# A change to a kernel

A Trainium2 kernel in raw Bass. Each change is traced through the code before it is run; then its result is given, and at the end why.

## The inputs

The reference program's inputs, by name, type and shape:

~~~text
x: float32 [2, 512, 1024]
ctx_4096: float32 [2, 1024, 1024]
L0_attn_Wqkv: float32 [1024, 768]
L0_attn_bqkv: float32 [768]
L0_attn_Wo: float32 [256, 1024]
L0_attn_bo: float32 [1024]
L0_xattn_x1_scale: float32 [1]
L0_xattn_x1_zp: float32 [1]
L0_xattn_x2_scale: float32 [1]
L0_xattn_x2_zp: float32 [1]
L0_ffn_c1_w: float32 [16, 1024]
L0_ffn_c2_w: float32 [3584, 16]
L0_ffn_w1: float32 [3584, 1024]
L0_ffn_w2t: float32 [3584, 1024]
~~~

## The kernel

This version passes the check below. Parts that the changes do not touch are left out, as marked.

~~~python
from contextlib import ExitStack
import concourse.bass as bass
from concourse import mybir
P = 128
F32 = mybir.dt.float32
F32R = mybir.dt.float32r
BF16 = mybir.dt.bfloat16
ALU = mybir.AluOpType
ACT = mybir.ActivationFunctionType
AX = mybir.AxisListType
KB = 1024
BANK = 512
U1_BANK = 4
# ... lines 14 to 20 stand in the diff
def job_order():
    both = lambda kind, a: [(kind, a, 0), (kind, a, 1)]
    jobs = both("T1", 0) + both("T1", 1) + both("T1", 2) + [("V", 0, 0)] + both("T1", 3)
    jobs += [("V", 0, 1), ("Q", 0, 0), ("R", 0), ("Q", 0, 1), ("R", 1), ("Q", 0, 2), ("Q", 0, 3), ("V", 1, 0)]
# ... lines 25 to 41 left out
PLAIN = 2
FIRST_ORDER = [(0, 0), (1, 0), (0, 1), (1, 1)]
PLAIN_ORDER = [(0, 1), (1, 1), (0, 0), (1, 0)]
FAST_ORDER = [(0, 0), (1, 1), (0, 1), (1, 0)]
C_BANK = {(0, 0): 4, (0, 1): 2, (1, 1): 1, (1, 0): 0}
FIRST_C_BANK = {(0, 0): 5, (1, 0): 0, (0, 1): 2, (1, 1): 1}
# ... lines 48 to 53 stand in the diff
def nth(*job):
    return JOBS.index(job)
def last_in(b):
# ... lines 57 to 59 left out
def nth_chain(rnd, t):
    return next(n for n, (r, first, count) in enumerate(CHAINS) if r == rnd and first <= t < first + count)
def decoder_layer(nc, x_in, xT_in, ctx_in, wqkv, bqk, bv, wo, bo, s1, z1, s2, z2, c1, c2, w1, w2, out):
    D = x_in.shape[2]
    NT = x_in.shape[0]
    NB = 2
    TB = NT // NB
    KD = D // P
    HD = wqkv.shape[3]
    DC = HD // P
    RANK = c1.shape[2]
    SLOTS = P // RANK
    BLK = 64
    NG = c2.shape[0]
# ... lines 74 to 79 stand in the diff
    def at(name, kb, shape, dt):
        t = nc.alloc_sbuf_tensor_at(name, shape, dt, offset=base + int(kb * KB))
        size = 2 if dt == BF16 else 4
        for d in shape[1:]:
            size *= d
        assert base + int(kb * KB) + size <= nc.sbuf_usable_end, name
        return t
    x = at("x", 0, [P, NT, D], F32)
    xT_hi = [at(f"xT_hi{b}", 32 + 32 * b, [P, KD, SB], F32R) for b in range(NB)]
    xT_lo = [at(f"xT_lo{b}", 48 + 32 * b, [P, KD, SB], F32R) for b in range(NB)]
    xT_raw = at("xT_raw", 80, [P, KD, SB], F32)
# ... lines 91 to 93 left out
    q_hi, q_lo, k_hi, k_lo, v_hi, v_lo = (
        [at(f"{n}{b}", 144 + 24 * b + 4 * i, [P, TB, HD] if n[0] == "v" else [P, DC, SB], F32R) for b in range(NB)]
# ... lines 96 to 117 left out
    H = KD // 2
    T_hi = {n: at(f"T{n}_hi", 96 + 16 * i, [P, H, SB], F32R) for i, n in enumerate((1, 2, 4))}
    T_lo = {n: at(f"T{n}_lo", 104 + 16 * i, [P, H, SB], F32R) for i, n in enumerate((1, 2, 4))}
    h_hi = at("h_hi", 144, [P, GJ, NT * P], F32R)
    h_lo = at("h_lo", 152, [P, GJ, NT * P], F32R)
    w2_hi = at("w2_hi", 160, [P, GJ, D], F32R)
    w2_lo = at("w2_lo", 168, [P, GJ, D], F32R)
    lo_r11, lo_r12, lo_r21, lo_r22, cut_tmp, lo_A11, lo_S1, slot0, slot1, slot2 = (
        at(n, 176 + 2 * i, [P, H, P], F32R) for i, n in enumerate((
            "lo_r11", "lo_r12", "lo_r21", "lo_r22", "cut_tmp", "lo_A11", "lo_S1", "slot0", "slot1", "slot2")))
    r11, r12, r21, r22, tmp = (at(n, 176 + 2 * i, [P, H, P], F32) for i, n in enumerate((
        "r11", "r12", "r21", "r22", "tmp")))
    raws = (r11, r12, r21, r22)
    T_raw = {n: at(f"T{n}_raw", 104 + 16 * i, [P, H, SB], F32) for i, n in enumerate((1, 2, 4))}
    T_raw[3] = at("T3_raw", 80, [P, H, SB], F32)
    T3_part = at("T3_part", 64, [P, H, SB], F32)
# ... lines 134 to 139 stand in the diff
    bo_b = at("bo_b", 200, [P, D], F32)
    bv_b = at("bv_b", 204, [P, HD], F32)
    smalls = [206.0]
    def small(name, shape, dt):
        t = at(name, smalls[0], shape, dt)
        size = 2 if dt == BF16 else 4
        for d in shape[1:]:
            size *= d
        smalls[0] += (size + 31) // 32 * 32 / KB
# ... lines 149 to 155 stand in the diff
    order = small("order", [P, BLK], BF16)
    stats = small("stats", [P, NT, 12], F32)
    sdev = small("sdev", [P, NT], F32)
    mv = small("mv", [P, NT, 2], F32)
    rstd = small("rstd", [P, NT], F32)
    nmr = small("nmr", [P, NT], F32)
# ... lines 162 to 164 left out
    smax = small("smax", [P, NT], F32)
    nbias = small("nbias", [P, NT], F32)
    qmul = small("qmul", [P, NT], F32)
    qadd = small("qadd", [P, NT], F32)
    psum_row = small("psum_row", [P, NT], F32)
    q1_sum = small("q1_sum", [P, NT], F32)
# ... lines 171 to 176 left out
    with ExitStack() as ctx:
        banks = ctx.enter_context(nc.psum_tensor("bank", [P, 8 * BANK], F32))
        bank = [banks[:, i * BANK:(i + 1) * BANK] for i in range(8)]
# ... lines 180 to 184 left out
        q1T_bank = bank[7][:, :].bitcast(BF16)
        def sem(name):
            return ctx.enter_context(nc.semaphore(name))
        x_loaded = [sem(f"x_loaded{t}") for t in range(NT)]
# ... lines 189 to 196 left out
        r_loaded = [sem(f"r_loaded{i}") for i in range(4)]
        w2_loaded = [sem(f"w2_loaded{j}") for j in range(2)]
        stored = sem("stored")
# ... lines 200 to 205 stand in the diff
        hi_done = sem("hi_done")
        bank_free = sem("bank_free")
        vec = sem("vec")
# ... lines 209 to 234 left out
        q1T_done = sem("q1T_done")
# ... lines 236 to 249 left out
        comb_done = sem("comb_done")
        w2_hi_done = sem("w2_hi_done")
        w2_lo_done = sem("w2_lo_done")
# ... lines 253 to 259 stand in the diff
        pick_ready = sem("pick_ready")
        prod_done = sem("prod_done")
        p1_copied = sem("p1_copied")
        sum_done = sem("sum_done")
        hid_done = sem("hid_done")
        h_hi_done = sem("h_hi_done")
# ... lines 266 to 268 left out
        def job_bank(*job):
            return bank[nth(*job) % RING]
# ... lines 271 to 274 left out
        def token_pair(p, h):
            return (slice(None), slice(4 * h, 4 * h + 4), slice(2 * p * P, 2 * (p + 1) * P))
        def on_act(rnd, t):
            return rnd == 2 or rnd == 1 and t < TB
        def nth_var(rnd, t):
            return t if rnd == 1 else TB + t
        def value_halves(b, i):
# ... lines 282 to 288 stand in the diff
            return (g - PLAIN) * 7 + 4 * PLAIN
        def fast(g, per, n):
            return (g - PLAIN) * per + (n + 1)
        def summed(g, name):
            return fast(g, len(SUMS), SUMS.index(name))
        def c_order(g):
            if isinstance(g, int) and g < PLAIN:
                return PLAIN_ORDER if g else FIRST_ORDER
            return FAST_ORDER
        def tile_order(g):
            first = isinstance(g, int) and g == 0
            return list(range(NT)) if first else list(range(TB, NT)) + list(range(TB))
        def c_bank(g, r, b):
            first = isinstance(g, int) and g == 0
            return (FIRST_C_BANK if first else C_BANK)[r, b]
        def pair_order(g):
            swapped = isinstance(g, int) and 0 < g < PLAIN
            return (2, 3, 0, 1) if swapped else (0, 1, 2, 3)
        def unit_banks(g):
            return FIRST_BANKS if isinstance(g, int) and g == 0 else UNIT_BANKS
        def last_unit_on(g, b):
            return max(p for p in range(NU) if unit_banks(g)[p] == b)
        def xT_block(a, b):
            return xT_hi[b][:, H * a:H * a + H, :], xT_lo[b][:, H * a:H * a + H, :]
        B11, B12, B21, B22 = xT_block(0, 0), xT_block(0, 1), xT_block(1, 0), xT_block(1, 1)
# ... lines 314 to 320 stand in the diff
            def load_x(*tiles):
                for t in tiles:
                    sp.dma_start(x[:, t, :], x_in[t]).then_inc(x_loaded[t], 16)
            def load_W(i, *halves):
                for h in halves:
                    k = slice(h * KD // 2, (h + 1) * KD // 2)
                    sp.dma_start(W_raw[:, i, k, :], wqkv[i][:, k, :]).then_inc(W_loaded[i][h], 16)
# ... lines 328 to 331 left out
            for dst, src in ((bqk_s[:, :], bqk), (bv_b[:, :], bv.partition_broadcast(P)),
                             (bo_b[:, :], bo.partition_broadcast(P))):
                sp.dma_start(dst, src).then_inc(bias_loaded, 16)
# ... lines 335 to 337 left out
            sp.dma_start(xT_raw[:, :, :], xT_in).then_inc(xT_loaded, 16)
            for i, src in enumerate((s1, z1, s2, z2)):
                sp.dma_start(qp[:, i:i + 1], src.partition_broadcast(P)).then_inc(qp_loaded, 16)
            sp.wait_ge(mm_done, nth("Q", 0, 3) + 1)
            for i in range(NB * KD):
                if i >= 4:
                    sp.wait_ge(q2_done, i - 3)
                sp.dma_start(ctx_slot[i % 4], ctx_in[i]).then_inc(ctx_loaded[i % 4], 16)
            def load_r(g, i):
                r, a = divmod(i, 2)
                sp.dma_start(raws[i][:, :, :].rearrange("p k m -> p (k m)"),
                             w1[g * GJ + r][:, a * BANK:(a + 1) * BANK]).then_inc(r_loaded[i], 16)
            def load_w2(g, j):
                sp.dma_start(w2_raw[:, j, :], w2[g * GJ + j]).then_inc(w2_loaded[j], 16)
            def load_c2(g):
                for i in range(SLOTS):
                    sp.dma_start(c2_raw[RANK * i:RANK * (i + 1), :], c2[g]).then_inc(c2_loaded, 16)
            sp.wait_ge(mm_done, nth("V", 1, 1) + 1)
            sp.dma_start(c1_raw[:, :, :], c1).then_inc(c1_loaded, 16)
            sp.wait_ge(mm_done, nth("O", 1, 1) + 1)
            for i in range(4):
                load_r(0, i)
            for j in range(GJ):
                load_w2(0, j)
            sp.wait_ge(mm_done, nth("CB", 1, 1) + 1)
# ... lines 363 to 379 stand in the diff
                t = tile_order(NG - 1)[p // 2]
                sp.wait_ge(unit_added, (NG - 1) * NU + p + 1)
                sp.dma_start(out[t], x[:, t, :]).then_inc(stored, 16)
            t = tile_order(NG - 1)[NT - 1]
            for n in range(2):
                c = slice(n * BANK, (n + 1) * BANK)
                sp.wait_ge(unit_added, (NG - 1) * NU + NU - 1 + n)
                sp.dma_start(out[t][:, c], x[:, t, c]).then_inc(stored, 16)
            sp.wait_ge(stored, 16 * (NT + 1))
        @block.gpsimd
        def _(pool):
            nc.gpsimd.memset(id_f[:, :], 0.0).then_inc(ident_zeroed, 1)
            pool.wait_ge(ident_zeroed, 1)
            nc.gpsimd.affine_select(out=id_f[:, :], in_=id_f[:, :], compare_op=ALU.not_equal, fill=1.0,
                                    base=0, pattern=[[-1, P]], channel_multiplier=1).then_inc(ident_ready, 1)
            for n, i in enumerate(W_ORDER):
                for h in range(2):
# ... lines 397 to 401 left out
                    nc.gpsimd.tensor_tensor(W_lo[:, i, k, :], W_raw[:, i, k, :], W_hi[:, i, k, :].bitcast(F32),
                                            ALU.subtract).then_inc(W_lo_done, 1)
            pool.wait_ge(bias_loaded, 48)
            def add_bo(*tiles):
                for t in tiles:
# ... lines 407 to 410 left out
                    nc.gpsimd.tensor_tensor(x[:, t, :], x[:, t, :], bo_b[:, :], ALU.add).then_inc(bo_added, 1)
            def lo_xT(p):
                for h in range(2):
                    pool.wait_ge(xT_hi_done, 2 * p + h + 1)
                    at_pair = token_pair(p, h)
                    nc.gpsimd.tensor_tensor(xT_lo[1][at_pair], xT_raw[at_pair], xT_hi[1][at_pair].bitcast(F32),
                                            ALU.subtract).then_inc(xT_lo_done, 1)
# ... lines 418 to 422 left out
            def add_q2(b, i):
                if i == 1:
                    if b == 0:
                        pool.wait_ge(bo_added, NT)
# ... lines 427 to 431 left out
                add = q2_sum[b][:, :].bitcast(F32) if i > 1 else q2[b][:, 0, :]
                nc.gpsimd.tensor_tensor(q2_sum[b][:, :], add, q2[b][:, i, :],
                                        ALU.add).then_inc(q2_summed if i == KD - 1 else summing, 1)
            def cut_Wo():
                pool.wait_ge(Wo_hi_done, 1)
                nc.gpsimd.tensor_tensor(Wo_lo[:, :, :], Wo_raw[:, :, :], Wo_hi[:, :, :].bitcast(F32),
                                        ALU.subtract).then_inc(Wo_lo_done, 1)
            def convert_ctx(*tiles):
                for i in tiles:
# ... lines 441 to 443 left out
                    nc.gpsimd.tensor_scalar(q2[i // KD][:, i % KD, :], ctx_slot[i % 4], -(ROUND + CENTRE), 1.0,
                                            ALU.add, ALU.mult).then_inc(q2_done, 1)
# ... lines 446 to 463 left out
            nc.gpsimd.tensor_tensor(odd, c1_wide.to_broadcast([P, KD, SLOTS // 2, RANK]), odd.bitcast(F32),
                                    ALU.subtract).then_inc(c1_done, 1)
            for i in range(1, KD):
                add_q2(1, i)
            def add_corr(t):
                pool.wait_ge(normed, TB + t + 1)
                pool.wait_ge(bank_free, nth("CB", t // TB, 1) + 1)
                nc.gpsimd.tensor_tensor(x[:, t, :], x[:, t, :], corr[:, t // TB, :], ALU.add).then_inc(corr_added, 1)
            def norm3(t):
# ... lines 473 to 475 left out
                nc.gpsimd.tensor_scalar(xn3[t % 4][:, :], x[:, t, :], rstd[:, t:t + 1], nmr[:, t:t + 1], ALU.mult,
                                        ALU.add).then_inc(normed3, 1)
            def lo_A(g, i, raw, hi, lo):
                pool.wait_ge(A_hi_done, cuts_before(g) + (i + 1))
                nc.gpsimd.tensor_tensor(lo[:, :, :], raw[:, :, :], hi[:, :, :].bitcast(F32), ALU.subtract).then_inc(A_lo_done, 1)
            def lo_w2(g, j):
                pool.wait_ge(w2_hi_done, g * GJ + (j + 1))
                nc.gpsimd.tensor_tensor(w2_lo[:, j, :], w2_raw[:, j, :], w2_hi[:, j, :].bitcast(F32), ALU.subtract).then_inc(w2_lo_done, 1)
# ... lines 484 to 486 left out
            def T_step(dst, a, b, op, half):
                k = slice(2 * half, 2 * half + 2)
                a, b = (v[:, k, :].bitcast(F32) for v in (a, b))
                nc.gpsimd.tensor_tensor(dst[:, k, :], a, b, op).then_inc(T_summing, 1)
# ... lines 491 to 496 left out
            def sum_T2(half):
                T_step(T_raw[2], B22[0], T_raw[1], ALU.subtract, half)
                T_step(T_raw[2], T_raw[2], B22[1], ALU.add, half)
            def sum_T4(half):
                T_step(T_raw[4], B21[0], T_raw[2], ALU.subtract, half)
                T_step(T_raw[4], T_raw[4], B21[1], ALU.add, half)
            def sum_T3(half):
                T_step(T3_part, B22[0], B12[0], ALU.subtract, half)
                T_step(T3_part, T3_part, B22[1], ALU.add, half)
                T_step(T_raw[3], T3_part, B12[1], ALU.subtract, half)
            def lo_T(n, half):
                pool.wait_ge(T_hi_done, 2 * (1, 2, 4, 3).index(n) + half + 1)
                k = slice(2 * half, 2 * half + 2)
                nc.gpsimd.tensor_tensor(T_lo[n][:, k, :], T_raw[n][:, k, :], T_hi[n][:, k, :].bitcast(F32),
                                        ALU.subtract).then_inc(T_lo_done, 1)
            plain_lo(0, 0)
# ... lines 513 to 519 stand in the diff
                plain_lo(0, i)
            for t in range(6, NT):
                norm3(t)
            lo_w2(0, 0)
            lo_w2(0, 1)
            pool.wait_ge(bank_free, NJ)
            pool.wait_ge(mm_done, nth("XA", NT - 1, 1) + 1)
# ... lines 527 to 537 left out
            lo_w2(1, 0)
            lo_w2(1, 1)
            lo_T(2, 0)
            lo_T(2, 1)
            pool.wait_ge(hid_done, 4 * (PLAIN - 1) + 2)
# ... lines 543 to 545 left out
            lo_T(4, 1)
            lo_T(3, 0)
            lo_T(3, 1)
# ... lines 549 to 554 stand in the diff
                combine(g, 0, tmp, r21, r22, ALU.add)
                lo_A(g, 0, r11, slot0, lo_A11)
                lo_A(g, 1, tmp, slot1, lo_S1)
                combine(g, 1, tmp, tmp, r11, ALU.subtract)
                combine(g, 2, r21, r11, r21, ALU.subtract)
                pool.wait_ge(r_loaded[1], g * 16 + 16)
# ... lines 561 to 571 stand in the diff
                n = nth_chain(rnd, t)
                s = slice(t, t + CHAINS[n][2])
                if on_act(rnd, t):
                    act.wait_ge(var_done, nth_var(rnd, s.stop - 1) + 1)
                else:
                    act.wait_ge(mv_done, s.stop if rnd == 0 else NT + s.stop - TB)
# ... lines 578 to 586 left out
            def norm(rnd, t):
# ... lines 588 to 594 left out
                dst = xn[:, t % 2, :]
                mul, add = (qmul, qadd) if rnd == 1 else (rstd, nmr)
# ... lines 597 to 617 left out
            def hi_Q(b, c):
# ... lines 619 to 621 left out
                dst = (q_hi if c < DC else k_hi)[b]
                nc.scalar.activation(dst[:, c % DC, :], job_bank("Q", b, c)[:, :], ACT.Identity,
                                     bias=bqk_s[:, c:c + 1], scale=1.0).then_inc(hi_done, 1)
            def hi_V(b, i):
# ... lines 626 to 628 left out
                if (b, i) == (0, 0):
                    for s, pv in enumerate(value_halves(0, 0)):
                        last = nc.scalar.activation(v_hi[0][:, s, :], pv, ACT.Copy)
                    last.then_inc(hi_done, 1)
# ... lines 633 to 657 left out
            def copy_q1T(t):
                act.wait_ge(q1T_done, t + 1)
# ... lines 660 to 663 left out
            def centre_q1(t):
# ... lines 665 to 669 left out
                if t >= 4:
                    act.wait_ge(q1T_done, t - 3)
# ... lines 672 to 675 left out
            def plain_hi(g, i):
                if i == 0:
                    if g == 0:
                        act.wait_ge(mm_done, nth("O", 1, 1) + 1)
                    else:
                        act.wait_ge(hid_done, 4 * g)
                act.wait_ge(r_loaded[i], 16 * g + 16)
                hi_A(g, i, raws[i], (slot0, slot1, slot2, cut_tmp)[i])
            def hi_w2(g, j):
                act.wait_ge(w2_loaded[j], g * 16 + 16)
                if isinstance(g, int) and g == 0:
                    act.wait_ge(mm_done, nth("XA", NT - 1, 1) + 1)
                nc.scalar.activation(w2_hi[:, j, :], w2_raw[:, j, :], ACT.Copy).then_inc(w2_hi_done, 1)
            def hi_T_sum(n, half):
                act.wait_ge(T_summing, {1: 3, 2: 8, 4: 12, 3: 17}[n] + {1: 3, 2: 2, 4: 2, 3: 3}[n] * half)
# ... lines 691 to 697 stand in the diff
                    act.wait_ge(mm_done, nth("U", 0) + 1)
                else:
                    act.wait_ge(u1_done, 1)
                nc.scalar.activation(u_stack[:, b * SB:(b + 1) * SB], u_bank[b][:, :], ACT.Copy).then_inc(u_hi_done, 1)
            def hi_h(g, r, b):
                if isinstance(g, int) and g < PLAIN:
                    act.wait_ge(hid_done, 4 * g + c_order(g).index((r, b)) + 1)
                else:
                    act.wait_ge(sum_done, summed(g, f"c{r + 1}{b + 1}"))
                nc.scalar.activation(h_hi[:, r, b * SB:(b + 1) * SB], bank[c_bank(g, r, b)][:, :],
                                     ACT.Relu).then_inc(h_hi_done, 1)
            def both(f, *a):
                f(*a, 0)
                f(*a, 1)
            act.wait_ge(eps_ready, 1)
# ... lines 713 to 838 left out
            act.wait_ge(score_done, PAIRS)
# ... lines 840 to 847 left out
            hi_w2(1, 0)
            hi_w2(1, 1)
# ... lines 850 to 852 left out
            with act.Fori(PLAIN, NG) as g:
                act.wait_ge(hid_done, g * 4)
                act.wait_ge(r_loaded[0], g * 16 + 16)
                hi_A(g, 0, r11, slot0)
                act.wait_ge(comb_done, fast(g, 4, 0))
                hi_A(g, 1, tmp, slot1)
                act.wait_ge(comb_done, fast(g, 4, 1))
                hi_A(g, 2, tmp, slot2)
# ... lines 861 to 874 stand in the diff
                for c in FAST_ORDER[1:]:
                    hi_h(g, *c)
        @block.vector
        def _(dve):
# ... lines 879 to 892 left out
            def mean_of(rnd, kind, t):
                dve.wait_ge(bank_free, nth(kind, t, 1) + 1)
                nc.vector.tensor_scalar(mean32[rnd][:, t:t + 1], row_sum[rnd][:, t:t + 1], -1.0 / (32 * D), None,
                                        ALU.mult).then_inc(mean_ready, 1)
            def norm_scale(rnd, t):
# ... lines 898 to 907 left out
                if rnd == 1:
                    nc.vector.tensor_scalar(qmul[:, s], rstd_ps[:, s], inv1, None, ALU.mult)
                    link(nc.vector.scalar_tensor_tensor(nmr_ps[:, s], mean, minus, rstd_ps[:, s], ALU.mult, ALU.mult))
                    nc.vector.tensor_scalar(qadd[:, s], nmr_ps[:, s], inv1, qp[:, 1:2], ALU.mult,
                                            ALU.add).then_inc(rstd_ready, 1)
                else:
                    nc.vector.reciprocal(rstd[:, s], root[:, s])
                    nc.vector.scalar_tensor_tensor(nmr[:, s], mean, minus, rstd_ps[:, s], ALU.mult,
                                                   ALU.mult).then_inc(rstd_ready, 1)
# ... lines 917 to 924 left out
            def norm_xT(p):
# ... lines 926 to 929 left out
                for h in range(2):
                    part = xT_raw[token_pair(p, h)]
                    link(nc.vector.tensor_tensor(part, part, scale, ALU.mult))
                    last = nc.vector.tensor_tensor(part, part, shift, ALU.add)
                    if h == 0:
                        last.then_inc(xT_normed, 1)
# ... lines 936 to 942 left out
            def lo_V(b, i):
                dve.wait_ge(mm_done, nth("V", b, i) + 1)
                if (b, i) == (0, 0):
                    for pv in value_halves(0, 0):
                        last = nc.vector.tensor_tensor(pv, pv, bv_b[:, :], ALU.add)
                    last.then_inc(vbias_added, 1)
                    dve.wait_ge(hi_done, nth_hi("V", 0, 0) + 1)
                    for s, pv in enumerate(value_halves(0, 0)):
                        last = nc.vector.tensor_tensor(v_lo[0][:, s, :], pv, v_hi[0][:, s, :].bitcast(F32), ALU.subtract)
# ... lines 952 to 954 left out
                nc.vector.tensor_tensor(
                    pv, pv, bv_b[:, :].rearrange("p (o d) -> p o d", o=1).to_broadcast([P, 2, HD]),
                    ALU.add).then_inc(vbias_added, 1)
# ... lines 958 to 960 left out
            def maxima(b):
                for i in range(TB):
# ... lines 963 to 965 left out
                    nc.vector.tensor_scalar(nbias[:, n:n + 1], smax[:, n:n + 1], -SCALE, None,
                                            ALU.mult).then_inc(nbias_ready, 1)
# ... lines 968 to 982 left out
            def add_WO(t):
                dve.wait_ge(bo_added, t + 1)
                dve.wait_ge(mm_done, nth("WO", t, 1) + 1)
                if on_act(1, t):
                    nc.vector.scalar_tensor_tensor(x[:, t, :], job_pair("WO", t), pinv[:, t:t + 1], x[:, t, :], ALU.mult,
                                                   ALU.add, accum_out=row_sum[1][:, t:t + 1]).then_inc(bank_free, 2)
                    mean_of(1, "WO", t)
                else:
                    nc.vector.scalar_tensor_tensor(x[:, t, :], job_pair("WO", t), pinv[:, t:t + 1], x[:, t, :], ALU.mult,
                                                   ALU.add).then_inc(bank_free, 2)
            def round_ctx(i):
                r = ctx_slot[i % 4]
                dve.wait_ge(ctx_scaled, i + 1)
                nc.vector.tensor_scalar(r, r, QMAX, ROUND, ALU.min, ALU.add).then_inc(ctx_rounded, 1)
            def round_q1(t):
                r = xn[:, t % 2, :]
                dve.wait_ge(normed, TB + t + 1)
                nc.vector.tensor_scalar(r, r, QMAX, ROUND, ALU.min, ALU.add).then_inc(q1_rounded, 1)
# ... lines 1001 to 1005 left out
            def row_biases():
                dve.wait_ge(q1_done, NT)
                nc.vector.tensor_scalar(rowbias[:, :], q1_sum[:, :], rb_mul, rb_add, ALU.mult,
                                        ALU.add).then_inc(rowbias_ready, 1)
# ... lines 1010 to 1025 left out
            def cut_c2(g, off=0):
                dve.wait_ge(c2_loaded, g * (16 * SLOTS) + 16 * SLOTS)
                half = slice(P // 2, P)
                link(nc.vector.tensor_copy(c2_stack[:, :], c2_raw[:, :]), off)
                nc.vector.tensor_tensor(c2_stack[half, :], c2_raw[half, :], c2_stack[half, :].bitcast(F32),
                                        ALU.subtract).then_inc(c2_done, 1)
            def late_c2():
                half = slice(P // 2, P)
                dve.wait_ge(c2_hi_done, 1)
                nc.vector.tensor_tensor(c2_stack[half, :], c2_raw[half, :], c2_stack[half, :].bitcast(F32),
                                        ALU.subtract).then_inc(c2_done, 1)
# ... lines 1037 to 1043 stand in the diff
                first = cmax[:, :].rearrange("p (b o) -> p b o", o=1).to_broadcast(wide)
                dve.wait_ge(score_done, g * PAIRS + (n + 1))
                link(nc.vector.tensor_reduce(bmax[:, :], sc, AX.X, ALU.max), off)
# ... lines 1047 to 1053 stand in the diff
                nc.vector.scalar_tensor_tensor(h_lo[:, r, s], bank[c_bank(g, r, b)][:, :], 0.0,
                                               h_hi[:, r, s].bitcast(F32), ALU.max, ALU.subtract).then_inc(h_lo_done, 1)
            def add_sum(dst, src, part):
# ... lines 1057 to 1085 stand in the diff
                c = slice(n * BANK, (n + 1) * BANK)
                dve.wait_ge(unit_done, g * NU + (p + 1))
                if isinstance(g, int) and g == 0:
                    if p == 0:
                        dve.wait_ge(rowbias_ready, 1)
                        dve.wait_ge(normed3, NT)
                    nc.vector.scalar_tensor_tensor(x[:, t, c], bank[unit_banks(g)[p]][:, :], rowbias[:, t:t + 1],
                                                   x[:, t, c], ALU.add, ALU.add).then_inc(unit_added, 1)
                else:
                    nc.vector.tensor_tensor(x[:, t, c], bank[unit_banks(g)[p]][:, :], x[:, t, c],
                                            ALU.add).then_inc(unit_added, 1)
# ... lines 1097 to 1134 left out
            nc.vector.scalar_tensor_tensor(rb_add, rb_mul, float(D), d1, ALU.mult, ALU.mult).then_inc(qp_ready, 1)
# ... lines 1136 to 1147 left out
            nc.vector.tensor_copy(id_b[:, :], id_f[:, :]).then_inc(id_b_ready, 1)
# ... lines 1149 to 1158 left out
            nc.vector.tensor_scalar(ones_r[:, :], id_f[:, :], 0.0, 1.0, ALU.mult, ALU.add).then_inc(ones_r_ready, 1)
# ... lines 1160 to 1210 left out
            cut_c2(0)
            row_biases()
            dve.wait_ge(order_ready, 1)
# ... lines 1214 to 1221 stand in the diff
            lo_h(0, 1, 0)
            pick_first(0, 2)
            pick_first(0, 3)
            dve.wait_ge(score_done, PAIRS)
# ... lines 1226 to 1251 left out
            for g in range(1, PLAIN):
                unit_sums(g - 1)
                dve.wait_ge(score_done, g * PAIRS + PAIRS)
# ... lines 1255 to 1261 left out
            with dve.Fori(PLAIN, NG - 1) as g:
                off = (g - PLAIN) * links
                dve.wait_ge(score_done, g * PAIRS + PAIRS)
# ... lines 1265 to 1273 left out
        def _(pe):
# ... lines 1275 to 1280 left out
            def split_mm(dst, pairs, between=lambda n: None, open_ended=False):
                for n, ((ah, al), (bh, bl)) in enumerate(pairs):
# ... lines 1283 to 1285 left out
                    last = nc.tensor.matmul(dst, al, bh, start=False, stop=n == len(pairs) - 1 and not open_ended)
                return last
            def transpose_norm(rnd, t):
# ... lines 1289 to 1292 left out
                for h in range(2):
                    job = ("T1" if rnd == 0 else "T3", t, h)
                    take_bank(*job)
                    for k in range(4):
                        c = slice((4 * h + k) * P, (4 * h + k + 1) * P)
                        src = xn3[t % 4][:, c] if rnd == 2 else xn[:, t % 2, c]
                        last = nc.tensor.transpose(job_bank(*job)[:, k * P:(k + 1) * P], src, id_f[:, :])
                    last.then_inc(mm_done, 1)
            def spread_rows(p):
                pe.wait_ge(rstd_ready, nth_chain(0, TB) + 1)
                take_bank("R", p)
                for s, rows in enumerate((rstd, nmr)):
                    for i in range(2):
                        t, c = TB + 2 * p + i, (2 * s + i) * P
                        last = nc.tensor.transpose(job_bank("R", p)[:, c:c + P],
                                                   rows[:, t:t + 1].to_broadcast([P, P]), id_f[:, :])
                last.then_inc(mm_done, 1)
            def first_values(between):
# ... lines 1311 to 1327 left out
                for s in range(2):
                    made("T1", s, 1)
                    for k in range(KD):
                        last = nc.tensor.matmul(out[s], xT_lo[0][:, k, cols[s]], W_hi[:, 2, k, :], start=False,
# ... lines 1332 to 1334 left out
                last.then_inc(mm_done, 1)
# ... lines 1336 to 1343 left out
            def project_v(b, i, halfway=lambda: None):
# ... lines 1345 to 1348 left out
                for s in range(2):
# ... lines 1350 to 1355 left out
                    last = split_mm(job_bank("V", b, i)[:, s * HD:(s + 1) * HD],
                                    [((xT_hi[b][:, k, m], xT_lo[b][:, k, m]), (W_hi[:, 2, k, :], W_lo[:, 2, k, :]))
                                     for k in range(KD)], second_half)
                last.then_inc(mm_done, 1)
# ... lines 1360 to 1367 left out
            def transpose_probs(b, i):
                take_bank("PT", b, i)
                pe.wait_ge(exp_done, b * TB + i + 1)
                for k in range(TB):
                    last = nc.tensor.transpose(job_bank("PT", b, i)[:, k * P:(k + 1) * P],
                                               probs[:, i, k * P:(k + 1) * P], id_f[:, :])
                last.then_inc(mm_done, 1)
# ... lines 1375 to 1401 left out
            def transpose_q1(t):
# ... lines 1403 to 1405 left out
                for k in range(KD):
                    last = nc.tensor.transpose(q1T_bank[:, k * P:(k + 1) * P], q1[:, t % 4, k * P:(k + 1) * P],
                                               id_b[:, :])
                last.then_inc(q1T_done, 1)
            def quantised_product(t):
# ... lines 1411 to 1415 left out
                for n in range(2):
                    take_bank("XA", t, n)
                    for k in range(KD):
                        last = nc.tensor.matmul(job_bank("XA", t, n)[:, :], q1T[:, t % 2, k, :],
                                                q2[t // TB][:, k, n * BANK:(n + 1) * BANK],
                                                start=k == 0, stop=k == KD - 1)
                    last.then_inc(mm_done, 1)
            def rank_projection(b):
# ... lines 1424 to 1429 left out
                for part in (xT_hi, xT_lo):
# ... lines 1431 to 1434 left out
                    for k in range(KD):
                        last = nc.tensor.matmul(u_bank[b][:, :], c1_cut[:, k].rearrange("p s r -> p (s r)"),
                                                part[b][:, k, :], start=k == 0 and part is xT_hi,
                                                stop=k == KD - 1 and part is xT_lo)
                last.then_inc(u1_done if b else mm_done, 1)
            def score_pair(g, n):
                if n == 0:
                    pe.wait_ge(c2_done, g + 1)
                if isinstance(g, int) and g == 0:
# ... lines 1444 to 1448 left out
                    if n >= 2:
                        pe.wait_ge(pick_ready, n - 1)
                else:
                    pe.wait_ge(pick_ready, g * PAIRS + (n - 1))
                for s in range(2):
                    t = 2 * pair_order(g)[n] + s
                    last = nc.tensor.matmul(score_bank[n % 2][:, s * GH:(s + 1) * GH], u_stack[:, t * P:(t + 1) * P],
                                            c2_stack[:, :], start=True, stop=True)
                last.then_inc(score_done, 1)
            def product(dst, hi, lo, B, first, closed=False, between=lambda n: None):
                B_hi, B_lo = B
                for k in range(H):
                    between(k)
                    nc.tensor.matmul(dst, hi[:, k, :], B_hi[:, k, :], start=first and k == 0, stop=False)
# ... lines 1463 to 1479 stand in the diff
                else:
                    before = g - 1
                    pe.wait_ge(unit_added, before * NU + (last_unit_on(before, b) + 1))
            def plain_hidden(g, r, b, between=lambda n: None, opened=False):
                dst = bank[c_bank(g, r, b)][:, :]
                if not opened:
                    hidden_bank(g, c_bank(g, r, b))
                for a in range(2):
                    i = 2 * r + a
                    pe.wait_ge(A_lo_done, cuts_before(g) + i + 1)
                    last = product(dst, (slot0, slot1, slot2, cut_tmp)[i], (lo_A11, lo_r12, lo_r21, lo_r22)[i], xT_block(a, b),
                                   a == 0 and not opened, a == 1 and opened, lambda k: between(H * a + k))
                if opened:
                    last.then_inc(hid_done, 1)
            def fast_hidden(g):
# ... lines 1495 to 1498 left out
                product(bank[0][:, :], slot0, lo_A11, B11, True, True).then_inc(prod_done, 1)
# ... lines 1500 to 1502 left out
                product(bank[2][:, :], slot1, lo_S1, (T_hi[1], T_lo[1]), True, True).then_inc(prod_done, 1)
                hidden_bank(g, 1)
                cut_ready(2)
                pe.wait_ge(T_lo_done, 4)
# ... lines 1507 to 1527 stand in the diff
                if b in banks[:p]:
                    before = max(q for q in range(p) if banks[q] == b)
                    pe.wait_ge(unit_added, g * NU + (before + 1))
                elif b in [c_bank(g, *c) for c in c_order(g)]:
                    pe.wait_ge(h_lo_done, g * 4 + ([c_bank(g, *c) for c in c_order(g)].index(b) + 1))
                elif b == 3 and not (isinstance(g, int) and g < PLAIN):
                    pe.wait_ge(sum_done, summed(g, "v22"))
# ... lines 1535 to 1538 left out
            def outputs(g, last_group=False):
                for p in range(NU):
                    t, n = tile_order(g)[p // 2], p % 2
                    if p % NT == 0:
# ... lines 1543 to 1546 left out
                    dst = bank[unit_banks(g)[p]][:, :]
                    for j in range(GJ):
                        if p == 0:
                            pe.wait_ge(w2_lo_done, g * GJ + (j + 1))
                        nc.tensor.matmul(dst, h_hi[:, j, m], w2_hi[:, j, c], start=j == 0, stop=False)
                        nc.tensor.matmul(dst, h_hi[:, j, m], w2_lo[:, j, c], start=False, stop=False)
                        last = nc.tensor.matmul(dst, h_lo[:, j, m], w2_hi[:, j, c], start=False, stop=j == GJ - 1)
                    last.then_inc(unit_done, 1)
# ... lines 1555 to 1619 left out
            score_pair(0, 0)
            score_pair(0, 1)
            transpose_norm(2, 6)
# ... lines 1623 to 1629 stand in the diff
            hidden_mask(0, 0, 1)
            hidden_mask(0, 1, 1)
            for g in range(1, PLAIN):
# ... lines 1633 to 1635 left out
                hidden_mask(g, *PLAIN_ORDER[0])
                hidden_mask(g, *PLAIN_ORDER[1])
                pe.wait_ge(pick_ready, g * PAIRS + PAIRS)
                for c in PLAIN_ORDER[2:]:
                    hidden_bank(g, c_bank(g, *c))
                    opening_mask(g, *c)
                for c in PLAIN_ORDER[2:]:
                    plain_hidden(g, *c, opened=True)
            outputs(PLAIN - 1)
# ... lines 1645 to 1649 left out
def kernel(x, ctx_4096, L0_attn_Wqkv, L0_attn_bqkv, L0_attn_Wo, L0_attn_bo, L0_xattn_x1_scale, L0_xattn_x1_zp,
# ... lines 1651 to 1656 left out
    B, S, D = x.shape
    HD = D // 4
# ... lines 1659 to 1684 left out
~~~

## The check

Each version is built for the chip and then run in the instruction-level simulator with its race detector on. The run must end, and the outputs must be finite and agree with the reference within bounds. A version can fail by a data race, a semaphore race, a deadlock, NaN or inf, wrong values, a read of memory that it has not written, or a refusal by the build. The simulator fills memory that was never written with NaN and refuses most reads of bytes that still belong to an earlier tile.

## Change 1, to the kernel above

~~~diff
--- before.py
+++ after.py
@@ -14,7 +14,7 @@
 RING = 6
 EPS = 1e-5
 WARM = 44
-FLOOR = -2.0 ** 120
+PICK_STEP = 2.0 ** 120
 ROUND = 12582912.0
 QMAX = 255.0
 CENTRE = 128.0
@@ -48,6 +48,7 @@
 FIRST_BANKS = [3, 4, 5, 0, 2, 1, 3, 4, 5, 0, 2, 1, 3, 4, 5, 0]
 UNIT_BANKS = [5, 3, 4, 1, 2, 0, 5, 3, 4, 1, 2, 0, 5, 3, 4, 1]
 SUMS = ("u2", "u4", "c11", "u7", "v22", "c22", "c12", "c21")
+PRODS, MASKED = 3, 3
 CHAINS = [(0, 0, 1), (0, 1, 1), (0, 2, 2), (0, 4, 4), (1, 0, 2), (1, 2, 2), (1, 4, 2), (1, 6, 2), (2, 0, 2), (2, 2, 2), (2, 4, 2), (2, 6, 2)]
 W_ORDER = (2, 0, 1)
 HI_KINDS = ("T1", "Q", "V", "PT", "O", "T3")
@@ -74,6 +75,7 @@
     GH = c2.shape[2]
     GJ = GH // P
     SB = TB * P
+    PAIRS = NT // 2
     SCALE = 1.0 / 16.0
     assert (D, NT, HD, GH, SB, HD ** 0.5) == (1024, 8, 256, BANK // 2, BANK, 1 / SCALE)
     base = (nc.sbuf_base + 31) // 32 * 32
@@ -134,6 +136,8 @@
     w2_raw = at("w2_raw", 168, [P, GJ, D], F32)
     sums = at("sums", 144, [P, 2, GJ, NT * P], F32)
     pick = at("pick", 196, [P, NT, GH], BF16)
+    pick_pair = at("pick_pair", 196, [P, 2, 2, GH], BF16)
+    mask_T = [at("mask_T0", 198, [P, TB, GJ, P], BF16), at("mask_T1", 150, [P, TB, GJ, P], BF16)]
     u_stack = at("u_stack", 200, [P, NT * P], F32R)
     c2_raw = at("c2_raw", 204, [P, GH], F32)
     c2_stack = at("c2_stack", 205, [P, GH], F32R)
@@ -149,7 +153,6 @@
         return t
     id_f = small("id_f", [P, P], F32)
     id_b = small("id_b", [P, P], BF16)
-    floor_b = id_b
     bqk_s = small("bqk_s", [P, 2 * DC], F32)
     consts = small("consts", [P, 3], F32)
     eps, eps_root, uncentre = (consts[:, i:i + 1] for i in range(3))
@@ -200,6 +203,7 @@
         ident_zeroed = sem("ident_zeroed")
         ident_ready = sem("ident_ready")
         id_b_ready = sem("id_b_ready")
+        order_counted = sem("order_counted")
         order_ready = sem("order_ready")
         qp_ready = sem("qp_ready")
         mm_done = sem("mm_done")
@@ -253,7 +257,9 @@
         T_summing = sem("T_summing")
         T_hi_done = sem("T_hi_done")
         T_lo_done = sem("T_lo_done")
-        floor_ready = sem("floor_ready")
+        mask_loaded = [sem(f"mask_loaded{n}") for n in range(PAIRS)]
+        turning = sem("turning")
+        masked = sem("masked")
         c2_done = sem("c2_done")
         c2_hi_done = sem("c2_hi_done")
         score_done = sem("score_done")
@@ -282,7 +288,6 @@
             first, second = (bank[7], job_bank("V", b, i)) if (b, i) == (0, 0) else 2 * (job_bank("V", b, i),)
             return first[:, 0:HD], second[:, HD:2 * HD]
         NU = 2 * NT
-        PAIRS = NT // 2
         def cuts_before(g):
             if isinstance(g, int) and g < PLAIN:
                 return 4 * g
@@ -314,7 +319,11 @@
         T_hi[3], T_lo[3] = B12
         u7, u4 = sums[:, 0, 1, 0:SB], sums[:, 1, 1, 0:SB]
         u2, p1 = sums[:, 0, 0, SB:], sums[:, 1, 0, SB:]
-        v22 = sums[:, 1, 1, SB:]
+        u4_masked = p1
+        def mask_of(r, b):
+            return mask_T[b][:, :, r, :]
+        def by_tile(part):
+            return part.rearrange("p (t m) -> p t m", t=TB)
         block = ctx.enter_context(nc.Block())
         @block.sync
         def _(sp):
@@ -363,17 +372,33 @@
             load_c2(0)
             sp.wait_ge(c2_done, 1)
             load_c2(1)
-            def next_group(g, last):
+            def turn_mask(g, n):
+                sp.wait_ge(pick_ready, g * PAIRS + (n + 1))
+                sp.sem_inc(turning, 1)
+                half = slice(2 * (n % 2), 2 * (n % 2) + 2)
+                sp.dma_start_transpose(mask_T[n // 2][:, half, :, :].rearrange("p t r m -> p (t r) m"),
+                                       pick_pair[:, n % 2, :, :].rearrange("p t h -> p (t h)")
+                                       ).then_inc(mask_loaded[n], 16)
+            def next_group(g, last, masks=True):
                 sp.wait_ge(hid_done, g * 4 + 4)
                 for i in (2, 3, 0, 1):
                     load_r(g + 1, i)
                 if not last:
                     sp.wait_ge(c2_done, g + 2)
                     load_c2(g + 2)
+                if masks:
+                    sp.wait_ge(masked, fast(g + 1, MASKED, -1))
+                    turn_mask(g + 1, 0)
+                    turn_mask(g + 1, 1)
                 sp.wait_ge(unit_done, g * NU + NU)
                 for j in range(GJ):
                     load_w2(g + 1, j)
-            with sp.Fori(0, NG - 2) as g:
+                if masks:
+                    turn_mask(g + 1, 2)
+                    turn_mask(g + 1, 3)
+            for g in range(PLAIN - 1):
+                next_group(g, False, masks=False)
+            with sp.Fori(PLAIN - 1, NG - 2) as g:
                 next_group(g, False)
             next_group(NG - 2, True)
             for p in range(1, NU - 2, 2):
@@ -513,7 +538,9 @@
             for t in range(NT):
                 add_corr(t)
             nc.gpsimd.iota(order[:, :], pattern=[[-1, BLK]], base=BLK, channel_multiplier=0,
-                           allow_small_or_imprecise_dtypes=True).then_inc(order_ready, 1)
+                           allow_small_or_imprecise_dtypes=True).then_inc(order_counted, 1)
+            pool.wait_ge(order_counted, 1)
+            nc.gpsimd.tensor_scalar(order[:, :], order[:, :], PICK_STEP, 0.0, ALU.mult, ALU.add).then_inc(order_ready, 1)
             for t in range(6):
                 norm3(t)
             for i in range(1, 4):
@@ -549,6 +576,10 @@
             def combine(g, n, dst, a, b, op):
                 nc.gpsimd.tensor_tensor(dst[:, :, :], a[:, :, :], b[:, :, :], op).then_inc(comb_done, 1)
                 pool.wait_ge(comb_done, fast(g, 4, n))
+            def add_mask(g, dst, part, r, b):
+                for n in range(2):
+                    pool.wait_ge(mask_loaded[2 * b + n], (g - PLAIN) * 16 + 16)
+                nc.gpsimd.tensor_tensor(by_tile(dst), by_tile(part), mask_of(r, b), ALU.add).then_inc(masked, 1)
             with pool.Fori(PLAIN, NG) as g:
                 pool.wait_ge(r_loaded[2], g * 16 + 16)
                 pool.wait_ge(r_loaded[3], g * 16 + 16)
@@ -561,11 +592,17 @@
                 combine(g, 3, r11, r12, tmp, ALU.subtract)
                 lo_A(g, 2, tmp, slot2, cut_tmp)
                 lo_A(g, 3, r12, slot0, lo_r12)
+                lo_w2(g, 0)
                 lo_A(g, 4, r21, slot1, lo_r21)
-                lo_w2(g, 0)
+                pool.wait_ge(sum_done, summed(g, "u2"))
+                add_mask(g, p1, p1, 0, 0)
                 lo_A(g, 5, r11, slot2, lo_r11)
+                pool.wait_ge(sum_done, summed(g, "c11"))
+                add_mask(g, u4_masked, u4, 0, 1)
+                lo_A(g, 6, r22, slot0, lo_r22)
+                pool.wait_ge(sum_done, summed(g, "u7"))
+                add_mask(g, u7, u7, 1, 0)
                 lo_w2(g, 1)
-                lo_A(g, 6, r22, slot0, lo_r22)
         @block.scalar
         def _(act):
             def roots(rnd, t):
@@ -691,7 +728,7 @@
                 k = slice(2 * half, 2 * half + 2)
                 nc.scalar.activation(T_hi[n][:, k, :], T_raw[n][:, k, :], ACT.Copy).then_inc(T_hi_done, 1)
             def copy_p1(g):
-                act.wait_ge(prod_done, fast(g, 4, 0))
+                act.wait_ge(prod_done, fast(g, PRODS, 0))
                 nc.scalar.activation(p1, bank[0][:, :], ACT.Copy).then_inc(p1_copied, 1)
             def hi_u(b):
                 if b == 0:
@@ -861,14 +898,14 @@
                 copy_p1(g)
                 act.wait_ge(r_loaded[1], g * 16 + 16)
                 hi_A(g, 3, r12, slot0)
-                act.wait_ge(prod_done, fast(g, 4, 1))
+                hi_w2(g, 0)
+                act.wait_ge(prod_done, fast(g, PRODS, 1))
                 act.wait_ge(comb_done, fast(g, 4, 2))
                 hi_A(g, 4, r21, slot1)
-                hi_w2(g, 0)
-                act.wait_ge(prod_done, fast(g, 4, 2))
+                hi_w2(g, 1)
+                act.wait_ge(prod_done, fast(g, PRODS, 2))
                 act.wait_ge(comb_done, fast(g, 4, 3))
                 hi_A(g, 5, r11, slot2)
-                hi_w2(g, 1)
                 hi_h(g, 0, 0)
                 act.wait_ge(r_loaded[3], g * 16 + 16)
                 hi_A(g, 6, r22, slot0)
@@ -1037,7 +1074,9 @@
             def pick_first(g, n, off=0):
                 i = pair_order(g)[n]
                 sc = score_bank[n % 2][:, :].rearrange("p (b w) -> p b w", w=BLK)
-                pk = pick[:, 2 * i:2 * i + 2, :].rearrange("p t (b w) -> p (t b) w", w=BLK)
+                plain = isinstance(g, int) and g < PLAIN
+                pk = pick[:, 2 * i:2 * i + 2, :] if plain else pick_pair[:, n % 2, :, :]
+                pk = pk.rearrange("p t (b w) -> p (t b) w", w=BLK)
                 wide = [P, BANK // BLK, BLK]
                 od = order[:, :].rearrange("p (o w) -> p o w", o=1).to_broadcast(wide)
                 top = bmax[:, :].rearrange("p (b o) -> p b o", o=1).to_broadcast(wide)
@@ -1047,7 +1086,11 @@
                 link(nc.vector.tensor_tensor(sc, sc, top, ALU.is_equal), off)
                 link(nc.vector.tensor_tensor(sc, sc, od, ALU.mult), off)
                 link(nc.vector.tensor_reduce(cmax[:, :], sc, AX.X, ALU.max), off)
-                nc.vector.tensor_tensor(pk, sc, first, ALU.not_equal).then_inc(pick_ready, 1)
+                if not plain and n >= 2:
+                    dve.wait_ge(mask_loaded[n - 2], (g - PLAIN) * 16 + 16)
+                elif not plain and not (isinstance(g, int) and g == PLAIN):
+                    dve.wait_ge(mask_loaded[n + 2], (g - PLAIN) * 16)
+                nc.vector.tensor_tensor(pk, sc, first, ALU.subtract).then_inc(pick_ready, 1)
             def lo_h(g, r, b):
                 dve.wait_ge(h_hi_done, g * 4 + (c_order(g).index((r, b)) + 1))
                 s = slice(b * SB, (b + 1) * SB)
@@ -1057,29 +1100,33 @@
                 return nc.vector.tensor_tensor(dst, bank[src][:, :], part, ALU.add).then_inc(sum_done, 1)
             def make_u2(g):
                 dve.wait_ge(p1_copied, fast(g, 1, 0))
-                dve.wait_ge(prod_done, fast(g, 4, 2))
+                dve.wait_ge(prod_done, fast(g, PRODS, 2))
                 add_sum(u2, 1, p1)
                 dve.wait_ge(sum_done, summed(g, "u2"))
             def make_u4(g):
                 add_sum(u4, 2, u2)
             def make_c11(g):
                 dve.wait_ge(hid_done, g * 4 + 1)
+                dve.wait_ge(masked, fast(g, MASKED, 0))
                 add_sum(bank[4][:, :], 4, p1)
             def make_u7(g):
-                dve.wait_ge(prod_done, fast(g, 4, 3))
+                dve.wait_ge(hid_done, g * 4 + 2)
                 add_sum(u7, 3, u2)
             def make_v22(g):
-                dve.wait_ge(sum_done, summed(g, "u7"))
-                add_sum(v22, 3, u4)
+                add_sum(bank[1][:, :], 3, u4)
             def make_c12(g):
                 dve.wait_ge(hid_done, g * 4 + 3)
-                add_sum(bank[2][:, :], 2, u4)
+                dve.wait_ge(masked, fast(g, MASKED, 1))
+                add_sum(bank[2][:, :], 2, u4_masked)
             def make_c22(g):
-                dve.wait_ge(hid_done, g * 4 + 2)
                 dve.wait_ge(sum_done, summed(g, "v22"))
-                add_sum(bank[1][:, :], 1, v22)
+                for n in (2, 3):
+                    dve.wait_ge(mask_loaded[n], (g - PLAIN) * 16 + 16)
+                nc.vector.tensor_tensor(by_tile(bank[1][:, :]), by_tile(bank[1][:, :]), mask_of(1, 1),
+                                        ALU.add).then_inc(sum_done, 1)
             def make_c21(g):
                 dve.wait_ge(hid_done, g * 4 + 4)
+                dve.wait_ge(masked, fast(g, MASKED, 2))
                 add_sum(bank[0][:, :], 0, u7)
             def add_unit(g, p):
                 t, n = tile_order(g)[p // 2], p % 2
@@ -1214,8 +1261,6 @@
             pick_first(0, 0)
             lo_T(2, 6)
             lo_T(2, 7)
-            dve.wait_ge(q1T_done, NT)
-            nc.vector.tensor_scalar(floor_b[:, :], id_f[:, :], FLOOR, None, ALU.mult).then_inc(floor_ready, 1)
             pick_first(0, 1)
             lo_u(1)
             lo_h(0, 0, 0)
@@ -1463,17 +1508,17 @@
                     nc.tensor.matmul(dst, hi[:, k, :], B_lo[:, k, :], start=False, stop=False)
                     last = nc.tensor.matmul(dst, lo[:, k, :], B_hi[:, k, :], start=False, stop=closed and k == H - 1)
                 return last
-            def hidden_mask(g, r, b, alone=False):
+            def hidden_mask(g, r, b):
                 pe.wait_ge(pick_ready, g * PAIRS + (pair_order(g).index(2 * b + 1) + 1))
                 for i in range(TB):
                     last = nc.tensor.matmul(bank[c_bank(g, r, b)][:, i * P:(i + 1) * P],
-                                            pick[:, TB * b + i, r * P:(r + 1) * P], floor_b[:, :], start=alone,
-                                            stop=alone or i == TB - 1)
+                                            pick[:, TB * b + i, r * P:(r + 1) * P], id_b[:, :], start=False,
+                                            stop=i == TB - 1)
                 last.then_inc(hid_done, 1)
             def opening_mask(g, r, b):
                 for i in range(TB):
                     nc.tensor.matmul(bank[c_bank(g, r, b)][:, i * P:(i + 1) * P],
-                                     pick[:, TB * b + i, r * P:(r + 1) * P], floor_b[:, :], start=i == 0, stop=False)
+                                     pick[:, TB * b + i, r * P:(r + 1) * P], id_b[:, :], start=i == 0, stop=False)
             def hidden_bank(g, b):
                 if isinstance(g, int) and g == 0:
                     pe.wait_ge(bank_free, last_in(b) + 1)
@@ -1507,21 +1552,17 @@
                 product(bank[1][:, :], slot2, cut_tmp, (T_hi[2], T_lo[2]), True, True).then_inc(prod_done, 1)
                 hidden_bank(g, 4)
                 cut_ready(3)
-                product(bank[4][:, :], slot0, lo_r12, B21, True)
-                hidden_mask(g, 0, 0)
-                pe.wait_ge(sum_done, summed(g, "u4"))
-                hidden_mask(g, 1, 1, alone=True)
-                opening_mask(g, 0, 1)
-                pe.wait_ge(p1_copied, fast(g, 1, 0))
-                opening_mask(g, 1, 0)
+                product(bank[4][:, :], slot0, lo_r12, B21, True, True).then_inc(hid_done, 1)
                 hidden_bank(g, 3)
                 cut_ready(4)
                 pe.wait_ge(T_lo_done, 8)
-                product(bank[3][:, :], slot1, lo_r21, (T_hi[3], T_lo[3]), True, True).then_inc(prod_done, 1)
+                product(bank[3][:, :], slot1, lo_r21, (T_hi[3], T_lo[3]), True, True).then_inc(hid_done, 1)
                 cut_ready(5)
-                product(bank[2][:, :], slot2, lo_r11, B22, False, True).then_inc(hid_done, 1)
+                pe.wait_ge(sum_done, summed(g, "u4"))
+                product(bank[2][:, :], slot2, lo_r11, B22, True, True).then_inc(hid_done, 1)
                 cut_ready(6)
-                product(bank[0][:, :], slot0, lo_r22, (T_hi[4], T_lo[4]), False, True).then_inc(hid_done, 1)
+                pe.wait_ge(p1_copied, fast(g, 1, 0))
+                product(bank[0][:, :], slot0, lo_r22, (T_hi[4], T_lo[4]), True, True).then_inc(hid_done, 1)
             def take_unit_bank(g, p):
                 banks = unit_banks(g)
                 b = banks[p]
@@ -1623,7 +1664,6 @@
             transpose_norm(2, 7)
             plain_hidden(0, 1, 0)
             rank_projection(1)
-            pe.wait_ge(floor_ready, 1)
             plain_hidden(0, 0, 1, within({0: [(hidden_mask, 0, 0), (hidden_mask, 1, 0)],
                                           4: [(score_pair, 2)], 6: [(score_pair, 3)]}))
             plain_hidden(0, 1, 1)
~~~

### Trace

1. Hunks in order.
   - `FLOOR` becomes `PICK_STEP = 2.0 ** 120`. `PRODS, MASKED = 3, 3` is added and `PAIRS` moves up.
   - New SBUF names are `pick_pair` at 196, `mask_T0` at 198 and `mask_T1` at 150. `floor_b` is removed.
   - New semaphores are `order_counted`, `mask_loaded[0..3]`, `turning` and `masked`. `floor_ready` is removed.
   - `v22` (158 to 160) goes. `u4_masked = p1`, `mask_of` and `by_tile` are added.
   - SP gains `turn_mask`, and its first group runs without masks.
   - Pool scales `order`, gains `add_mask`, and moves `lo_w2` and cut 6.
   - ACT uses `PRODS` and moves `hi_w2`.
   - DVE's `pick_first` subtracts and waits on `mask_loaded`. The sums change; v22 and c22 now live in bank 1.
   - PE drops the masks from `fast_hidden`, uses `id_b`, and drops the `floor_ready` wait.

2. Bytes, in KiB.
   - `pick_pair` is 2*2*256*2 = 2048 B, so 196 to 198.
   - `mask_T0` is 4*2*128*2 = 2048 B, so 198 to 200, ending where `u_stack` begins.
   - `mask_T1` is 150 to 152.
   - `sums` starts at 144: u2 is 146–148, u7 is 148–150, p1 is 154–156, u4 is 156–158.
   - `h_hi` [P, 2, 1024] fp32r starts at 144. Row r=0 is 144–148 and r=1 is 148–152, so `h_hi[:, 1, 512:]` is 150–152, exactly `mask_T1`.
   - `h_lo` (0,1) is 154–156, the bytes of p1.

3. Values. `order` holds 64..1, scaled to at most 2^126. `sc - first` is 0 at the pick and between -2^120 and -63*2^120 elsewhere, which is finite in fp32 and bf16. Multiplying by `id_b` only adds zeros. ReLU clears the masked entries. Does `id_b` still hold the identity? Its only overwrite, `floor_b`, is gone. Closed.

4. Transpose layout. The source is token p by column t*256 + r*128 + h. The destination is viewed as `p (t r) m`, so block (t r) on partition h holds the token columns. `mask_of(r, b)` = `mask_T[b][:, :, r, :]` matches the bank columns t*128+m. The dtype is 2-byte and the starts are 32-byte aligned. All transposes are issued from SP, so the Trainium skill's DMA page warning about two transposing streams does not apply.

5. SP trips.
   - g=1: `hid_done` 8 means the plain masks have been read from `pick`, so writing 198–200 is safe. `masked` ≥ (2-2)*3 = 0. `turn_mask(2, 0)` waits for `pick_ready` 9.
   - g=2: `masked` ≥ 3 covers both `mask_T0` readers of group 2.
   - `turn_mask(g + 1, 2)` follows `unit_done` g*16+16, so the matmuls reading `h_hi` are finished.
   - The last call uses g = NG-2 and prepares group NG-1.
   - Could it deadlock? `pick_first(g+1, 2)` waits for `mask_loaded[0]`, whose DMA needs `pick_ready` for pair 0 and `masked` of group g. Neither needs pair 2. Pair 3 waits for `mask_loaded[1]`, likewise independent. c22 needs masks 2 and 3, issued after the previous group's units. No cycle in the printed lines.

6. `pick_pair` reuse. n≥2 waits for transpose n-2 at (g-2)*16+16. For n<2 with g=3, the wait is `mask_loaded[n + 2]` at 16, the count after group 2. Each `mask_loaded[n]` has been waited for by its consumers before its next DMA is issued. Closed.

7. PE and counts. Products 0, 1, 2 fill banks 0, 2, 1 and give 3 `prod_done` per group, matching `PRODS`. Then `hid_done` +1 is bank 4, +2 bank 3, +3 bank 2, +4 bank 0. u7 waits for +2, c12 for +3, c21 for +4. Bank 2 restarts after u4 has read it: `pe.wait_ge(sum_done, summed(g, "u4"))`. Bank 0 restarts after `p1_copied`. Bank 1 was last read by u2, which DVE waited for. Each DVE sum has one PSUM input. Pool touches only SBUF. `hi_w2`/`lo_w2` keep the order hi, then lo. Closed.

8. `p1` and `u7` in place. `add_mask(g, p1, p1, 0, 0)` follows u2, and c11 waits for `masked` +1. Writing `u4_masked` over p1 follows `summed(g, "c11")`, c11 having been the last reader of p1. c12 waits for +2. u7 is masked after its sum, c21 waits for +3, and v22 uses u4 and bank 3, not u7. `lo_h(0, 1)` overwrites 154–156 only after c12 on DVE. Closed.

9. Is `mask_T1` finished with when `hi_h(g, 1, 1)` writes `h_hi[:, 1, 512:]`, bytes 150–152? Its readers are two:
   - DVE c22, reading `mask_of(1, 1)`.
   - Pool `add_mask(g, u4_masked, u4, 0, 1)`, reading `mask_T1[:, :, 0, :]`, 256-byte runs interleaved through the same 2 KiB.

   The ACT write waits only for `act.wait_ge(sum_done, summed(g, "c22"))`. In group 2 that is 6, since `SUMS` is u2, u4, c11, u7, v22, c22, c12, c21. The DVE reader is covered.

10. Does count 6 imply the Pool reader is done?
    - c11 waits for `masked` ≥ 1, the (0,0) mask.
    - u7 waits for `hid_done` +2, the bank 3 product, whose A cut is index 4. `lo_A(g, 4, ...)` comes before both of the first masks on Pool.
    - v22 has no wait of its own. c22 waits for v22 and `mask_loaded[2]`, `mask_loaded[3]`.

    None needs `masked` ≥ 2. The first sum that does is c12, the seventh increment. The DVE loop body is partly left out and unchanged, so it cannot name the new `masked`; the count order puts c22 before c12.

11. Can ACT's own earlier waits supply the order? Before the write ACT runs `hi_A(g, 5)`, `hi_h(g, 0, 0)` (needs c11), the `r_loaded[3]` wait and `hi_A(g, 6)`. Pool's sequence is `lo_A(g, 5)`, wait for c11, `add_mask(.., 0, 1)`, then `lo_A(g, 6)`. Only the completion of `lo_A(g, 6)`, or `hid_done` +4 behind it, would show that Pool had passed the mask. `lo_A(g, 6)` itself waits for `hi_A(g, 6)`, so `hi_A(g, 6)` cannot wait for it. The body of `hi_A` is left out, but its printed callers carry the slot waits outside it, and `masked` is new.
    One order: after c11, Pool is still in `add_mask` while DVE completes u7, v22 and c22, and ACT then writes 150–152. Nothing orders the Pool read against the ACT write.

12. Other `h_hi` writes: (0,1) covers u2 after c12, and u2's last reader is u7. (1,0) covers u7 after c21. Both are ordered. `mask_T0` overlays no hidden buffer. Only the (1,1) write is exposed.

13. Forecast. No build refusal, cycle or value error shows in the printed lines. The write-after-read on `mask_T1` between ACT `hi_h(g, 1, 1)` and Pool `add_mask` (0,1) recurs in every fast group from group 2, whatever the timing, and a race detector should report it there first. The remaining doubt is the hidden body of `hi_A` and the hidden part of the DVE loop.

Verdict before the run: it fails with a data race (chance of passing: 9 in 100).

### Result

The version failed with a data race.

~~~text
RaceCondition: Single-core race (core 0)
WRITE(h_hi_103) without proper synchronization with prior op READ(mask_T1_132) which is Pool instruction #128, but this WRITE is only synchronized with Pool instructions through #126.
Prior Instruction I-727 :  PL TensorTensor wait:S[mask_loaded3]>=R[Pool_tmp_713] out=[dt.float32@sums_128_set+2560:[[4096, 128], [1, 512]]] in=[dt.float32@sums_128_set+3072:[[4096, 128], [1, 512]], dt.bfloat16@mask_T1_132_set:[[1024, 128], [256, 4], [1, 128]]] op=AluOpType.add  update:S[masked]++1
Current Instruction I-1193 : ACT Activation wait:S[sum_done]>=R[Activation_tmp_1190] out=[dt.float32r@h_hi_103_set+1536:[[2048, 128], [1, 512]]] in=[dt.float32@bank_set+512:[[4096, 128], [1, 512]], 0, 1, 0] func=ActivationFunctionType.Relu  update:S[h_hi_done]++1
~~~

## Trying a fix

Steps 9 to 11 name this fault: ACT I-1193 writes `h_hi_103_set+1536`, while Pool I-727 (#128) reads `mask_T1_132`; ACT is synchronized with Pool only through #126. The writer must wait for the second `masked` of its group, directly in `hi_h` for (1, 1).

~~~diff
--- before.py
+++ after.py
@@ -742,4 +742,6 @@
                 else:
                     act.wait_ge(sum_done, summed(g, f"c{r + 1}{b + 1}"))
+                    if (r, b) == (1, 1):
+                        act.wait_ge(masked, fast(g, MASKED, 1))
                 nc.scalar.activation(h_hi[:, r, b * SB:(b + 1) * SB], bank[c_bank(g, r, b)][:, :],
                                      ACT.Relu).then_inc(h_hi_done, 1)
~~~

In group 2 the wait asks for `masked` of 2, which Pool's (0, 1) mask supplies after c11 and masks 2 and 3. None of these needs `hi_h(g, 1, 1)`, and `hi_A(g, 6)` precedes it, so no cycle arises. The third increment follows the counted two in Pool order. The other reader stays covered by c22. What remains is a second fault in later groups or left-out lines. Chance of passing: 83 in 100.

The patched version passed the check.

The run confirms that the added wait orders the write and that no second fault shows in the simulator; the patched version was not run on a chip. It cures the fault: the wait asks for the increment that Pool's second mask makes. It gives up only the overlap of `hi_h(g, 1, 1)` with that mask and keeps the whole change. The same wait in `make_c22` would also order it.

## Why change 1 failed

The rule, from the message, is that a write over bytes another engine reads needs a wait that implies the read's completion. A chip could be harmed: the Trainium skill's architecture overview calls unsynced concurrent access between engines a real hazard, and the hidden activations that `hi_h` writes could replace mask values before Pool adds them. The kernel before the change kept no mask at 150 KiB; its `pick` sat at 196.

The trace in hindsight. Steps 9 to 11 decided it: the byte overlap, the `sum_done` count of 6, and c12 as the first sum to need `masked` 2.
Step 3 is false in "-63*2^120": in a block whose first column is picked, an unpicked entry outside the maxima is 0 - 64*2^120, that is -2^126, still finite.
Step 11 is false in "Only the completion of `lo_A(g, 6)`, or `hid_done` +4": `masked` at 2, or `sum_done` at 7 through c12, shows it too.
Steps 10 and 11 rested on the left-out body of `hi_A` and part of the DVE loop; the message settles that neither gave the order. The patched version's pass supports steps 5 to 8 in the simulator.

To carry over. When a new buffer is laid over part of a later output, list every reader of it on every engine and check that the waits before the overwrite imply each one's completion, including readers that serve a different output block than the one being written.
